# A change to a kernel

A Trainium2 kernel in raw Bass. Each change is traced through the code before it is run; then its result is given, and at the end why.

## The inputs

From the reference program:

~~~python
kernel_name = 'mk_adaln_d1_jaxref_r4_58890e'
_drawn_inputs = setup_inputs
def setup_inputs(seed: int=0):
    np.random.seed(seed)
    _w = jnp.asarray
    def _L0_attn_setup():
        import jax, jax.numpy as jnp
        import numpy as np
        B, T, EMB, HEADS = (4, 512, 256, 16)
        CHUNK = EMB // HEADS
        key = jax.random.key(seed)
        kx, kq, kk, kv, ku = jax.random.split(key, 5)
        s = CHUNK ** (-0.5)
        return {'x': jax.random.normal(kx, (B, T, EMB), jnp.float32), 'Wq': jax.random.normal(kq, (CHUNK, CHUNK), jnp.float32) * s, 'Wk': jax.random.normal(kk, (CHUNK, CHUNK), jnp.float32) * s, 'Wv': jax.random.normal(kv, (CHUNK, CHUNK), jnp.float32) * s, 'Wu': jax.random.normal(ku, (EMB, EMB), jnp.float32) * EMB ** (-0.5), 'bu': jnp.zeros((EMB,), jnp.float32)}
    _L0_attn_in = _L0_attn_setup()
    def _L0_ffn_setup():
        import jax, jax.numpy as jnp
        import numpy as np
        E = 16
        K = 4
        NG = 4
        TG = 2
        SCALE = 2.5
        NORM_TOPK = True
        H = 256
        I = 128
        SH_I = I * 2
        B, S = (2, 512)
        key = jax.random.key(seed)
        ks = jax.random.split(key, 9)
        def w(k, shape, fan_in):
            return jax.random.normal(k, shape, jnp.float32) * (1.0 / np.sqrt(fan_in))
        return {'hidden_states': jax.random.normal(ks[0], (B, S, H), jnp.float32), 'gate_w': w(ks[1], (E, H), H), 'gate_bias': jnp.zeros((E,), jnp.float32), 'Wg': w(ks[2], (E, I, H), H), 'Wu': w(ks[3], (E, I, H), H), 'Wd': w(ks[4], (E, H, I), I), 'Ws_g': w(ks[5], (SH_I, H), H), 'Ws_u': w(ks[6], (SH_I, H), H), 'Ws_d': w(ks[7], (H, SH_I), SH_I)}
    _L0_ffn_in = _L0_ffn_setup()
    _L0_c = _w((lambda *s: np.random.randn(*s).astype(np.float32) * 0.05)(1, 256))
    _L0_wmod = _w((lambda *s: np.random.randn(*s).astype(np.float32) * 0.05)(256, 6 * 256) * 256 ** (-0.5))
    _d = {'L0_attn_x': _L0_attn_in['x'], 'L0_attn_Wq': _L0_attn_in['Wq'], 'L0_attn_Wk': _L0_attn_in['Wk'], 'L0_attn_Wv': _L0_attn_in['Wv'], 'L0_attn_Wu': _L0_attn_in['Wu'], 'L0_attn_bu': _L0_attn_in['bu'], 'L0_ffn_gate_w': _L0_ffn_in['gate_w'], 'L0_ffn_gate_bias': _L0_ffn_in['gate_bias'], 'L0_ffn_Wg': _L0_ffn_in['Wg'], 'L0_ffn_Wu': _L0_ffn_in['Wu'], 'L0_ffn_Wd': _L0_ffn_in['Wd'], 'L0_ffn_Ws_g': _L0_ffn_in['Ws_g'], 'L0_ffn_Ws_u': _L0_ffn_in['Ws_u'], 'L0_ffn_Ws_d': _L0_ffn_in['Ws_d'], 'L0_c': _L0_c, 'L0_wmod': _L0_wmod}
    _x0 = _d['L0_attn_x']
    _d['L0_attn_x'] = jax.random.normal(jax.random.fold_in(jax.random.key(seed), 1), (1, 4096, 256), dtype=_x0.dtype)
    del _x0
    return _d
def setup_inputs(seed=0):
    import zlib
    import numpy as np
    out = dict(_drawn_inputs(seed))
    spreads = {'L0_attn_bu': (0.0, 0.1), 'L0_ffn_gate_bias': (0.0, 0.1)}
    factors = {}
    for name, (base, spread) in spreads.items():
        noise = np.random.default_rng([zlib.crc32(name.encode()), seed]).standard_normal(out[name].shape)
        drawn = base * np.exp(spread * noise) if base else spread * noise
        out[name] = jnp.asarray(drawn.astype(out[name].dtype))
    for name, factor in factors.items():
        out[name] = (out[name] * factor).astype(out[name].dtype)
    return out
~~~

## The kernel

This version passes the check below. Parts that the changes do not touch are left out, as marked.

~~~python
import itertools
from contextlib import ExitStack
import concourse.bass as bass
from concourse import mybir
F32 = mybir.dt.float32
F32R = mybir.dt.float32r
BF16 = mybir.dt.bfloat16
I32 = mybir.dt.int32
ALU = mybir.AluOpType
ACT = mybir.ActivationFunctionType
AX_X = mybir.AxisListType.X
P = 128
T = 4096
D = 256
H = 16
C = D // H
NS = D // P
NT = T // P
BW = 512
NB = T // BW
TPB = BW // P
# ... lines 22 to 25 left out
HG = H // NG4
# ... lines 27 to 33 left out
TG = 2
RSCALE = 2.5
I = 128
SHARED = 2
U = SHARED + E
EARLY = 4
WU = 2 * NS * I + D
EPG = E // NG
XW = D + E + NG
NTILES = (T * TG + NG * (BW - 1)) // BW
FILLS = (NG * T + BW) // P
# ... lines 45 to 52 stand in the diff
def row_of_ones(eng, t, slot, g):
    row = RG * g + ROWS
    return eng.dma_start(t["K"][slot][row:row + 1, :, :].rearrange("a p (m n) -> a (p m) n", n=BW).bitcast(F32),
# ... lines 56 to 60 left out
def load_k_part(eng, t, d, G, ab, part, c0, c1, which):
    rows = d["ks"][part % 2, HG * C * G:HG * C * (G + 1), c0:c1]
    r0 = RG * ab + C * part
    eng.dma_start(t["K"][G % 2][r0:r0 + C, :, c0:c1].bitcast(F32),
                  rows.rearrange("(p g c) n -> g c p n", g=2, c=C)[ab]).then_inc(which, 16)
def load_q(eng, t, d, n):
    G, j = BLOCKS[n]
    for ab in range(2):
        for part in range(3):
            rows = d["qs"][part // 2, HG * C * G:HG * C * (G + 1), j * BW:(j + 1) * BW]
            r0 = RG * ab + C * part
            eng.dma_start(t["Q"][r0:r0 + C, n % QR, :, :].bitcast(F32),
                          rows.rearrange("(p g c) n -> g c p n", g=2, c=C)[ab]).then_inc(t["s_q"][n % QR], 16)
def stored(eng, t, c):
    eng.wait_ge(t["s_store"][c % 4], 16 * (c // 4 + 1))
def prepare(nc, t, d):
    with ExitStack() as ctx:
        def sb(name, shape, dt):
            return ctx.enter_context(nc.sbuf_tensor(name, shape, dt))
        def sem(name):
            return ctx.enter_context(nc.semaphore(name))
# ... lines 82 to 94 left out
        xn = sb("xn", [P, 2, TPB, D], F32)
        stats = sb("stats", [P, NT, 6], F32)
        mv = sb("mv", [P, NT, 2], F32)
        ve = sb("ve", [P, NT], F32)
        rstd = sb("rstd", [P, NT], F32)
# ... lines 100 to 105 left out
        tp = [ctx.enter_context(nc.psum_tensor(f"tp{i}", [P, BW], F32)) for i in range(2)]
# ... lines 107 to 116 left out
        s_grow, s_bc, s_ve, s_rstd, s_xn = sem("ga_row"), sem("ga_bcast"), sem("ve"), sem("rstd"), sem("xn")
        s_ones, s_wide = sem("ones_row"), sem("silu_c_wide")
        s_tp, s_hT, s_wbd = sem("transposed"), sem("hT_ready"), sem("wbd_ready")
# ... lines 120 to 123 left out
        with nc.Block() as block:
# ... lines 125 to 151 left out
            def _(pool):
# ... lines 153 to 168 left out
                def power(g):
                    pool.wait_ge(s_ve, g + 1)
                    c0, c1 = g * GT, (g + 1) * GT
                    pool.tensor_tensor(rstd[:, c0:c1], ve[:, c0:c1], half[:, c0:c1], ALU.pow).then_inc(s_rstd, 1)
                    pool.wait_ge(s_rstd, g + 1)
# ... lines 174 to 212 left out
                    yield dve.tensor_copy(t["modB"][:, 0, :], modr[:, 0:D])
                    yield dve.tensor_scalar(t["modB"][:, 1, :], modr[:, D:2 * D], 1.0, None, ALU.add)
# ... lines 215 to 365 left out
PAIRS = HG // 2
# ... lines 367 to 369 left out
S_RING = 2
# ... lines 371 to 380 left out
BLOCKS = [(G, j) for G in range(NG4) for j in (range(NB) if G % 2 == 0 else range(NB - 1, -1, -1))]
STEPS = [(G, j, k) for G, j in BLOCKS for k in key_order(j)]
# ... lines 383 to 388 left out
def halves(s):
    c0 = query_start(*STEPS[s][1:])
    return [(max(c0, h), h + BW // 2) for h in (0, BW // 2) if c0 < h + BW // 2]
PIECES_BEFORE = [sum(len(halves(i)) for i in range(s)) for s in range(len(STEPS) + 1)]
DIAGONALS_BEFORE = [sum(k >= TPB * j for G, j, k in STEPS[:s]) for s in range(len(STEPS) + 1)]
# ... lines 394 to 418 stand in the diff
            at += 5.5
            work += [(at, "RD", g)]
            work += [(at + 0.5 + 0.6 * i, "SC", divmod(i + TG * CHAINS[0][0], TG)) for i in range(TG * CHAINS[0][1])]
    return work
def attention_order():
    jobs = []
    for n, (G, j) in enumerate(BLOCKS):
        own = [(n, p, r, c, BW if c < j else (r + 1) * P) for r in range(TPB) for c in range(j + 1)
# ... lines 427 to 430 left out
    def target(now):
        for (s0, c0), (s1, c1) in zip(marks, marks[1:]):
            if now < s1:
                return c0 + (c1 - c0) * max(0.0, now - s0) / (s1 - s0)
        return marks[-1][1]
    pieces = [(s, h) for s in range(len(STEPS)) for h in range(len(halves(s)))]
    events, turned, closed, due = [], [], [], []
    ring, sent, asked, weighed = [0], [0], [0], [0]
# ... lines 439 to 445 left out
    def scores(now, most=len(jobs)):
# ... lines 447 to 459 left out
    def closing(now):
        before = len(events)
# ... lines 462 to 465 left out
        while closed and closed[0][0] <= now:
# ... lines 467 to 470 left out
            if G == NG4 - 1 and j >= NB - INSIDE:
                due.extend(follow_up(now, j))
                due.sort(key=lambda x: x[0])
        return 1 if len(events) > before and now >= FIRST[NB] else len(jobs)
# ... lines 475 to 480 stand in the diff
                ring[0] += 1
            taken = kind in ON_VECTOR
            events.append((kind, e))
        return taken and target(now) - sent[0] < BEHIND
# ... lines 485 to 500 left out
    for s, (G, j, k) in enumerate(STEPS):
# ... lines 502 to 522 left out
        for u, at in enumerate(LATE_AT):
# ... lines 524 to 529 left out
        for u, at in enumerate(cut_at, NX):
# ... lines 531 to 548 left out
        if not project(s + 1):
            scores(s + 1, most)
    weigh(len(STEPS), len(pieces))
# ... lines 552 to 558 stand in the diff
    with ExitStack() as ctx:
        def sb(name, shape, dt):
            return ctx.enter_context(nc.sbuf_tensor(name, shape, dt))
        def sem(name):
            return ctx.enter_context(nc.semaphore("at_" + name))
# ... lines 564 to 566 left out
        rt = t["routing"]
# ... lines 568 to 576 left out
        S = [ctx.enter_context(nc.psum_tensor(f"S{i}", [P, 2, BW], F32)) for i in range(S_RING)]
# ... lines 578 to 580 left out
        s_k = [None] + [sem(f"k{G}_in") for G in range(1, NG4)]
        s_q = t["s_q"]
        s_m = [sem(f"m_in{i}") for i in range(2)]
        s_ones, s_zero = t["s_ones"], sem("o_zero")
        s_full, s_free, s_nm = sem("s_full"), sem("s_free"), sem("nm_full")
        s_st, s_exp, s_pv, s_od, s_y = sem("st_full"), sem("exp_done"), sem("pv_done"), sem("od_done"), sem("y_chain")
        s_tri = sem("triangle_cleared")
        s_pad, s_pads = sem("pad_made"), sem("pads_out")
        s_wl, s_wp, s_ws = sem("w_in"), sem("w_parts"), sem("w_out")
# ... lines 590 to 592 left out
        for kind, e in events:
# ... lines 594 to 600 left out
            def need(name, which, value):
                if value > reached.get(name, 0):
                    reached[name] = value
                    eng.wait_ge(which, value)
# ... lines 605 to 607 left out
        with nc.Block() as block:
# ... lines 609 to 866 left out
            def _(dve):
# ... lines 868 to 871 left out
                for kind, e in events:
                    if kind == "S":
# ... lines 874 to 877 left out
                        a, step = TPB * p + r, PAIRS * TPB
# ... lines 879 to 893 left out
                    elif kind == "YO":
# ... lines 895 to 902 left out
                        dve.tensor_tensor(
# ... lines 904 to 906 left out
                            ALU.mult).then_inc(s_free, 1)
                    elif kind == "GS":
                        scale_wu(dve, t)
                    elif kind == "PT":
                        need("full", s_full, e[0] + 1)
                        dve.tensor_copy(t["yT"][:, :, :], S[e[0] % S_RING][:, :, :]).then_inc(s_free, 1)
                    elif kind == "PP":
                        need("full", s_full, e[0] + 1)
                        residual(dve, t, e[1], S[e[0] % S_RING]).then_inc(s_free, 1)
                    elif kind == "VA":
# ... lines 917 to 923 stand in the diff
                    elif kind == "PL":
                        slot_l, (b, i) = e
                        need("full", s_full, slot_l + 1)
                        dve.tensor_copy(rt["scores"][:, TPB * b + i:TPB * b + i + 2, :],
# ... lines 928 to 930 left out
                        if i:
                            dve.nop().then_inc(rt["s_lg"], 1)
                    elif kind == "RT":
                        g, times = e
                        if steps is None:
                            need("sig", rt["s_sig"], g + 1)
                            dve.wait_ge(rt["s_bias"], 16)
# ... lines 938 to 940 left out
                    elif kind == "CN":
# ... lines 942 to 944 left out
                        dve.tensor_copy(rt["counted"][:, 0:2 * CHAINS[g][1] * NG],
                                        S[slot_c % S_RING][:, 0, 0:2 * CHAINS[g][1] * NG]).then_inc(s_free, 1)
                        need("free", s_free, slot_c + 1)
                        steps = place_rows(dve, t, g, rt["counted"])
                    elif kind == "RD":
                        run_chain(dve, t, steps, 99)
                        steps, rt["open"] = None, []
                        dve.nop().then_inc(rt["s_rows"], 1)
def row_space(whole, nc, buf):
    at = [0]
# ... lines 955 to 958 left out
    def sem(name):
        return whole.enter_context(nc.semaphore(name))
# ... lines 961 to 963 left out
    yT, hn = (take(NS * BW).rearrange("p (s n) -> p s n", n=BW) for _ in range(2))
# ... lines 965 to 967 left out
    rows = take(NT * TG, I32).rearrange("p (n k) -> p n k", k=TG)
# ... lines 969 to 981 left out
    return dict(routing=r, yT=yT, hn=hn, wu=wu, token=token, rows=rows, tile_g=tile_g, tile_unit=tile_unit,
                tile_row=tile_row, tile_cw=tile_cw)
def routing_space(buf):
# ... lines 985 to 989 left out
    r, at = {}, 0
# ... lines 991 to 1005 left out
def place_in_order(b):
    return ROW_ORDER.index(b)
def x_of(t, b):
    return t["routing"]["x"][place_in_order(b) % XR]
def rows_of(t, b):
    return t["xe"][:, TPB * b:TPB * b + TPB, 0:D]
def linked(eng, t, name, ins):
    r = t["routing"]
    r["steps"][name] += 1
    ins.then_inc(r[name], 1)
    eng.wait_ge(r[name], r["steps"][name])
# ... lines 1017 to 1021 left out
def load_unit(sp, t, d, u):
    sp.dma_start(t["units"][:, u, :, :].rearrange("p a n -> p (a n)").bitcast(F32),
                 d["parts"][u].rearrange("p a n -> p (a n)")).then_inc(t["s_w"][0 if u < SHARED else 1], 16)
# ... lines 1025 to 1038 left out
    link(pool.tensor_copy(r["earlier"], r["every"]))
# ... lines 1040 to 1053 left out
def power(pool, t, b):
    r, o = t["routing"], place_in_order(b)
    pool.wait_ge(r["s_ve"], o + 1)
    pool.tensor_tensor(r["rstd"][:, o % 2, :], r["ve"][:, o % 2, :], r["half"], ALU.pow).then_inc(r["s_rstd"], 1)
# ... lines 1058 to 1066 left out
def scatter_tile(pool, t, d, n, k):
    pool.indirect_dma_start(d["lists"], bass.IndirectOffsetOnAxis(ap=t["rows"][:, n, k:k + 1], axis=0),
                            t["xe"][:, n, :], None).then_inc(t["s_sent"], 16)
def turn_rows(pe, t, rows, out):
    for s in range(NS):
        for i in range(TPB):
            ins = pe.transpose(out[:, s, i * P:(i + 1) * P], rows[:, i, s * P:(s + 1) * P], t["identf"][:, :])
    return ins
# ... lines 1075 to 1087 left out
def scale_wu(dve, t):
    r = t["routing"]
    dve.wait_ge(r["s_wu"], 16)
    for s in range(NS):
        dve.tensor_tensor(t["wu"][:, s, :], t["wu"][:, s, :], t["gab"][:, 0:D], ALU.mult).then_inc(r["s_wus"], 1)
def residual(dve, t, b, projected):
    dve.wait_ge(t["routing"]["s_xb"], place_in_order(b) + 1)
    x = x_of(t, b)
    return dve.tensor_tensor(x, x, projected[:, :, :].rearrange("p a (i n) -> p (a i) n", n=D), ALU.add)
def variance(dve, t, b, i):
    r, o = t["routing"], place_in_order(b) % 2
    for n in range(i, i + 2):
        ins = dve.bn_stats(r["stats"][:, o, n, :], x_of(t, b)[:, n, :])
    linked(dve, t, "s_norm", ins)
    if i:
        for n in range(TPB):
# ... lines 1104 to 1122 stand in the diff
    if step == 0:
        pool.wait_ge(r["s_rstd"], o + 1)
        for i in range(TPB):
            ins = pool.tensor_scalar(rows[:, i, :], x_of(t, b)[:, i, :], r["mv"][:, o % 2, i, 0:1],
                                     r["rstd"][:, o % 2, i:i + 1], ALU.subtract, ALU.mult)
        linked(pool, t, "s_pool", ins)
    elif step == 1:
        scale = t["modB"][:, 1, :].unsqueeze(1).broadcast_to([P, TPB, D])
        linked(pool, t, "s_pool", pool.tensor_tensor(rows, rows, scale, ALU.mult))
    else:
        shift = t["modB"][:, 0, :].unsqueeze(1).broadcast_to([P, TPB, D])
        pool.tensor_tensor(rows, rows, shift, ALU.add).then_inc(r["s_xn"], 1)
# ... lines 1135 to 1137 left out
def run_chain(dve, t, steps, times):
    for ins in itertools.islice(steps, times):
        if ins is None:
            return
        linked(dve, t, "s_route", ins)
def choose(dve, t, g, from_exp):
    r = t["routing"]
    t0, n = CHAINS[g]
    score, mask = chain_scores(t, g), r["chosen"][:, t0:t0 + n, :]
# ... lines 1147 to 1151 left out
        ins = dve.memset(grank[:, :, i:i + 1], float(NG - 1 - i))
# ... lines 1153 to 1170 left out
    dve.tensor_scalar(mask, grank, float(TG) - 0.5, None, ALU.is_lt).then_inc(r["s_mask"], 1)
# ... lines 1172 to 1176 left out
        ins = dve.max(top[:, i, :], sfc[:, i, :])
# ... lines 1178 to 1181 left out
        ins = dve.match_replace(left[:, i, :], top[:, i, :], sfc[:, i, :], MASKED)
# ... lines 1183 to 1190 left out
    xe = t["xe"][:, t0:t0 + n, :]
    dve.tensor_tensor(xe[:, :, D:D + E], score, wsum.unsqueeze(2).broadcast_to([P, n, E]), ALU.mult)
    yield dve.tensor_copy(xe[:, :, D + E:XW], t["token"][:, t0:t0 + n].unsqueeze(2).broadcast_to([P, n, XW - D - E]))
def count_places(pe, t, g, out):
    r = t["routing"]
    t0, n = CHAINS[g]
    pe.wait_ge(r["s_const"], 1)
    mask = r["chosen"][:, t0:t0 + n, :].rearrange("p t e -> p (t e)")
    pe.matmul(out[:, 0:n * NG], r["earlier"], mask, start=True, stop=True)
    return pe.matmul(out[:, n * NG:2 * n * NG], r["every"], mask, start=False, stop=True, skip_group_check=True)
def place_rows(dve, t, g, counted):
    r = t["routing"]
    t0, n = CHAINS[g]
    place, both, later, a, b = (r[k][:, 0:n] for k in ("place", "both", "later", "gs", "gtmp"))
    within, sums = (counted[:, i * n * NG:(i + 1) * n * NG].rearrange("p (t e) -> p t e", e=NG) for i in range(2))
    yield dve.tensor_copy(a, sums)
    step = 1
# ... lines 1208 to 1222 left out
    rows = t["rows"][:, t0:t0 + n, :]
    dve.tensor_copy(rows[:, :, 0], both)
    yield dve.tensor_copy(rows[:, :, 1], later)
def tile_table(dve, t):
    r = t["routing"]
    over, ntile, upto4, cum, past = (r[k] for k in ("over", "ntile", "upto4", "cum", "past"))
    count = r["carry"][:, 3, :]
# ... lines 1230 to 1243 left out
    yield dve.tensor_tensor(r["skip"], r["tile_no"], r["skip"], ALU.subtract)
    yield dve.tensor_scalar(r["row_f"], r["all_g"], float(T), None, ALU.mult)
    yield dve.scalar_tensor_tensor(out=r["row_f"], in0=r["skip"], scalar=float(BW), in1=r["row_f"],
# ... lines 1247 to 1253 stand in the diff
    for q, (kind, x) in enumerate(jobs):
        n = SHARED if kind == "S" else EPG
        items += [(q, k, k == n - 1) for k in range(n)]
# ... lines 1257 to 1268 stand in the diff
        uses += rest.get(it, [])
        if ("R", q + 1) in weighed_at and weighed_at["R", q + 1] == k:
# ... lines 1271 to 1277 stand in the diff
        def sem(name):
            return ctx.enter_context(nc.semaphore("ex_" + name))
        xe, rt = t["xe"], t["routing"]
        W = t["units"]
        ctx.enter_context(nc.sbuf_tensor("units_room", [P, U, 2, WU], F32R, side="right"))
        xs = sb("xs", [P, TPB, XW], F32)
        xb = xs[:, :, 0:D]
# ... lines 1285 to 1287 left out
        late = sb("late", [P, SPACE - 2 * TPB * D - 4 * WU], F32)
        hhi = sb("hhi", [P, 2, NS, BW], F32R)
        hlo = sb("hlo", [P, 2, NS, BW], F32R)
        sg = sb("sg", [P, 2, BW], F32)
# ... lines 1292 to 1296 left out
        idt = late[:, z0 + BW + 3 * NT + 4 * (NTILES + 1):][:, 0:4 * TPB].bitcast(I32).rearrange("p (a i) -> p a i", i=TPB)
        tp = ctx.enter_context(nc.psum_tensor("tpe", [P, NS, BW], F32))
        pair = [ctx.enter_context(nc.psum_tensor(f"gate_up{i}", [P, 2, BW], F32)) for i in range(2)]
# ... lines 1300 to 1307 stand in the diff
        s_tp, s_tpf, s_hi = sem("turned"), sem("turned_read"), sem("high")
# ... lines 1309 to 1314 stand in the diff
        def sent_upto(g):
            return 16 * TG * sum(n for t0, n in CHAINS[:g + 1])
        def needs(eng):
            reached = {}
            def need(name, which, value):
                if value > reached.get(name, 0):
                    reached[name] = value
                    eng.wait_ge(which, value)
            return need
        with nc.Block() as block:
# ... lines 1325 to 1339 stand in the diff
                        need("idt", s_idt, r)
                    row = sp.value_load(t["tile_row"][0:1, r:r + 1], min_val=0, max_val=NG * T)
                    sp.dma_start(xs[:, :, :], d["lists"][bass.ds(row, BW), :].rearrange("(i p) c -> p i c", p=P)
                                 ).then_inc(s_xs, 16)
                def weights(r):
                    need("tpf", s_tpf, use_of[("C", job_of[("R", r)])] + 1)
                    sp.dma_start(d["cwt"][E * r:E * r + E, :], zw[:, :]).then_inc(s_cws, 16)
# ... lines 1347 to 1354 left out
                def store(b):
                    need("took", s_took, job_of[("S", b)] + 1)
                    rows = x_of(t, b) if b in KEPT else rows_of(t, b)
# ... lines 1358 to 1386 stand in the diff
            @block.gpsimd
            def _(pool):
                need = needs(pool)
                def copy_up(m):
                    if m == 0:
                        need("w", t["s_w"][1], 16 * E)
# ... lines 1393 to 1398 stand in the diff
                    for part in range(2):
                        pool.tensor_copy(wup[:, m % 2, part, :],
                                         W[:, SHARED + m % EPG:U - EPG + m % EPG + 1, part, :][
# ... lines 1402 to 1412 left out
                def send(r, i):
# ... lines 1414 to 1416 left out
                    for b in own:
                        need(f"out{b}", s_out[b], 16)
                    pool.indirect_dma_start(d["out_rows"], bass.IndirectOffsetOnAxis(ap=idt[:, r % 4, i:i + 1], axis=0),
# ... lines 1420 to 1437 stand in the diff
                    for k in range(TG):
                        scatter_tile(pool, t, d, n, k)
                need("table", s_table, 1)
                units = {}
# ... lines 1442 to 1465 left out
            def _(pe):
                need = needs(pe)
                def turn(q):
# ... lines 1469 to 1474 left out
                    for half in range(NS):
                        for i in range(TPB):
                            rows = xe[:, TPB * x + i, :] if kind == "S" else xs[:, i, :]
# ... lines 1478 to 1508 left out
                def down(it):
                    q, k, last = items[it]
                    need("act", s_act, it + 1)
                    before, x = jobs[q - 1]
# ... lines 1513 to 1527 left out
                                            start=(k == 0 and m == 0 and i % 2 == 0), stop=(last and m == 2),
                                            skip_group_check=True)
                    ins.then_inc(s_d, 1)
# ... lines 1531 to 1540 stand in the diff
                        ins = count_places(pe, t, x, tp[:, 0, :])
                    ins.then_inc(s_tp, 1)
                need("w", t["s_w"][0], 16 * SHARED)
# ... lines 1544 to 1552 stand in the diff
                        down(it - 1)
                    if k == 0 and q + 1 < len(jobs):
# ... lines 1555 to 1561 left out
            def _(act):
                need = needs(act)
                def high(q):
                    if q >= 2:
                        need("u", s_u, ends[q - 2])
                    for half in range(NS):
                        need("tp", s_tp, written[("T", q)] - 1 + half)
                        act.activation(hhi[:, q % 2, half, :], tp[:, half, :], ACT.Copy).then_inc(s_hi, 1)
                def collect(q):
# ... lines 1571 to 1576 stand in the diff
                        need("sc", s_sc, 16 * TPB * (x - 1))
                    for i in range(0, TPB, 2):
                        act.activation(yo[:, x % 2, i:i + 2, :], ya[:, i:i + 2, :], ACT.Copy).then_inc(s_z, 1)
                def weights(q):
                    need("tp", s_tp, written[("C", q)])
                    need("cws", s_cws, 16 * jobs[q][1])
# ... lines 1583 to 1595 stand in the diff
                        if x == tail[1]:
                            need("tpf", s_tpf, use_of[use] + 1)
                            score = chain_scores(t, 2)
                            act.activation(score, score, ACT.Sigmoid).then_inc(rt["s_sig"], 1)
                high(0)
# ... lines 1601 to 1610 stand in the diff
                    need("pr", s_pr, it + 1)
                    act.activation(ahi[:, it % 2, :], sg[:, it % 2, :], ACT.Copy).then_inc(s_ahi, 1)
# ... lines 1613 to 1620 stand in the diff
                        weights(q + 1)
                collect(len(jobs) - 1)
            @block.vector
            def _(dve):
                need = needs(dve)
# ... lines 1626 to 1631 stand in the diff
                                                ALU.subtract)
                    ins.then_inc(s_tpf, 1)
# ... lines 1634 to 1638 left out
                def take(q):
                    b = jobs[q][1]
                    need("d", s_d, ends[q])
                    if b in KEPT:
# ... lines 1643 to 1685 stand in the diff
                    need("u", s_u, it + 1)
                    up = hu[it % 2]
                    if kind == "R":
                        need(f"cwb{k}", s_cwb[k], 16 * (x + 1))
                        m = tile_items.index(it)
                        dve.tensor_tensor(up, up, cwb[:, k, :], ALU.mult).then_inc(s_cu, 1)
                        need("cu", s_cu, m + 1)
                    need("sg", s_sg, it + 1)
                    dve.tensor_tensor(sg[:, it % 2, :], sg[:, it % 2, :], up, ALU.mult).then_inc(s_pr, 1)
# ... lines 1695 to 1697 left out
                    dve.tensor_tensor(alo[:, it % 2, :], sg[:, it % 2, :], ahi[:, it % 2, :].bitcast(F32),
                                      ALU.subtract).then_inc(s_act, 1)
# ... lines 1700 to 1709 stand in the diff
    with ExitStack() as ctx:
        def sb(c, name, shape, dt):
            return c.enter_context(nc.sbuf_tensor(name, shape, dt))
# ... lines 1713 to 1718 left out
        with nc.sbuf_tensor("units", [P, U, 2, WU], F32R, side="right") as units:
# ... lines 1720 to 1727 left out
            t["modB"] = sb(mid, "modB", [P, 2, D], F32)
# ... lines 1729 to 1748 left out
def kernel(**inputs):
# ... lines 1750 to 1753 left out
    def units(w, s):
        both = _np.concatenate([s.reshape(2, I, D), w], axis=0)
# ... lines 1756 to 1770 left out
    d["x1"] = nc.dram_tensor("x1", [NB, P, TPB * D], F32).ap()
# ... lines 1772 to 1780 left out
~~~

## The check

Each version is built for the chip and then run in the instruction-level simulator with its race detector on. The run must end, and the outputs must be finite and agree with the reference within bounds. A version can fail by a data race, a semaphore race, a deadlock, NaN or inf, wrong values, a read of memory that it has not written, or a refusal by the build. The simulator fills memory that was never written with NaN and refuses most reads of bytes that still belong to an earlier tile.

## Change 1, to the kernel above

~~~diff
--- before.py
+++ after.py
@@ -45,8 +45,8 @@
 XR = 3
 ROW_ORDER = list(range(NB - 1, -1, -1))
 INSIDE = NB - 2
-CHAINS = ((5 * TPB, 3 * TPB), (2 * TPB, 3 * TPB), (0, 2 * TPB))
-CHAIN_OF = [2, 2, 1, 1, 1, 0, 0, 0]
+CHAINS = ((5 * TPB, 3 * TPB), (3 * TPB, 2 * TPB), (0, 3 * TPB))
+CHAIN_OF = [2, 2, 2, 1, 1, 0, 0, 0]
 CHAIN_BLOCKS = [[b for b in ROW_ORDER if CHAIN_OF[b] == g] for g in range(len(CHAINS))]
 KEPT = ROW_ORDER[-XR:]
 QT = 3 * TPB
@@ -394,25 +394,28 @@
 BEHIND = 1
 IN_RING = ("PT", "PP", "PX", "PL", "CN")
 ON_VECTOR = ("PT", "PP", "VA", "ND", "PX", "RT")
-SOON = [0, 0, 0.5, 5, 5, 5, 6, 6]
+SOON = [0, 0, 0.5, 4, 4, 5, 6, 6]
+ON_POOL = (4, 5, 6, 7)
 SPACE = 8064
 def follow_up(now, b):
     at = now + SOON[b]
     work = [(at, "PT", b), (at + 1.0, "PP", b), (at + 2.0, "VA", (b, 0)), (at + 3.0, "VA", (b, 2)), (at + 3.1, "PW", b)]
-    if b == CHAINS[1][0] // TPB:
-        work += [(at + 4.0, "ND", b)]
+    if b not in ON_POOL:
+        work += [(at + 4.0, "ND", (b, 0)), (at + 5.0, "ND", (b, 1))]
         at -= 2.5
     else:
         work += [(at + 4.0 + 1.2 * i, "NP", (b, i)) for i in range(3)]
-    work += [(at + 8.5, "PX", b), (at + 9.5, "PL", (b, 0)), (at + 10.5, "PL", (b, 2)), (at + 8.0, "PB", (b, 0)),
-             (at + 9.2, "PB", (b, 2))]
+    late = 99.0 if b in KEPT else 0.0
+    work += [(at + 8.0 + late, "PB", (b, 0)), (at + 9.2 + late, "PB", (b, 2))]
     if b not in KEPT:
-        work += [(at + 12.0, "XS", b), (at + 14.0, "XL", b - XR)]
+        work += [(at + 8.5, "PX", b), (at + 9.5, "PL", (b, 0)), (at + 10.5, "PL", (b, 2)),
+                 (at + 12.0, "XS", b), (at + 14.0, "XL", b - XR)]
         if b > XR:
             work += [(at + 16.0, "XB", b - XR)]
     g = CHAIN_OF[b]
-    if b == CHAINS[g][0] // TPB:
-        work += [(at + 11.0, "SG", g)] + [(at + 11.5 + i, "RT", (g, 3)) for i in range(12)]
+    if b == CHAINS[g][0] // TPB and g < 2:
+        apart = 1.0 if g == 0 else 0.5
+        work += [(at + 11.0, "SG", g)] + [(at + 11.5 + apart * i, "RT", (g, 3)) for i in range(12)]
         if g == 0:
             at += 23.5
             work += [(at, "CN", g)] + [(at + 0.5 + i, "RT", (g, 3)) for i in range(5)]
@@ -475,6 +478,8 @@
     def project(now):
         taken = False
         while due and due[0][0] <= now and not taken:
+            if due[0][1] in ON_VECTOR and target(now) - sent[0] >= 1.5 and now < len(STEPS):
+                break
             _, kind, e = due.pop(0)
             if kind in IN_RING:
                 e = (ring[0], e)
@@ -552,7 +557,7 @@
     closing(len(STEPS) + 9)
     due[:] = [x for x in due if x[1] != "RT"]
     while due:
-        project(len(STEPS) + 99)
+        project(len(STEPS) + 999)
     assert sent[0] == len(jobs) and not turned and not closed
     return events
 def attend(nc, t, d):
@@ -917,7 +922,7 @@
                         need("free", s_free, slot_of["PP", e[0]] + 1)
                         variance(dve, t, *e)
                     elif kind == "ND":
-                        normalise(dve, t, e)
+                        normalise(dve, t, *e)
                     elif kind == "PX":
                         need("full", s_full, e[0] + 1)
                         dve.tensor_copy(t["hn"][:, :, :], S[e[0] % S_RING][:, :, :]).then_inc(s_free, 1)
@@ -1104,19 +1109,21 @@
             ins = dve.bn_aggr(r["mv"][:, o, n, :], r["stats"][:, o, n, :])
         linked(dve, t, "s_norm", ins)
         dve.tensor_scalar(r["ve"][:, o, :], r["mv"][:, o, :, 1], EPS, None, ALU.add).then_inc(r["s_ve"], 1)
-def normalise(dve, t, b):
+def normalise(dve, t, b, shift):
     r, o = t["routing"], place_in_order(b)
-    dve.wait_ge(r["s_rstd"], o + 1)
     rows = rows_of(t, b)
-    for i in range(TPB):
-        ins = dve.scalar_tensor_tensor(out=rows[:, i, :], in0=x_of(t, b)[:, i, :],
-                                       scalar=r["mv"][:, o % 2, i, 0:1], in1=t["modB"][:, 1, :],
-                                       op0=ALU.subtract, op1=ALU.mult)
-    linked(dve, t, "s_norm", ins)
-    for i in range(TPB):
-        ins = dve.scalar_tensor_tensor(out=rows[:, i, :], in0=rows[:, i, :], scalar=r["rstd"][:, o % 2, i:i + 1],
-                                       in1=t["modB"][:, 0, :], op0=ALU.mult, op1=ALU.add)
-    ins.then_inc(r["s_xn"], 1)
+    if not shift:
+        dve.wait_ge(r["s_rstd"], o + 1)
+        for i in range(TPB):
+            ins = dve.scalar_tensor_tensor(out=rows[:, i, :], in0=x_of(t, b)[:, i, :],
+                                           scalar=r["mv"][:, o % 2, i, 0:1], in1=t["modB"][:, 1, :],
+                                           op0=ALU.subtract, op1=ALU.mult)
+        linked(dve, t, "s_norm", ins)
+    else:
+        for i in range(TPB):
+            ins = dve.scalar_tensor_tensor(out=rows[:, i, :], in0=rows[:, i, :], scalar=r["rstd"][:, o % 2, i:i + 1],
+                                           in1=t["modB"][:, 0, :], op0=ALU.mult, op1=ALU.add)
+        ins.then_inc(r["s_xn"], 1)
 def normalise_step(pool, t, b, step):
     r, o = t["routing"], place_in_order(b)
     rows = rows_of(t, b)
@@ -1247,7 +1254,7 @@
                                    op0=ALU.mult, op1=ALU.add)
     yield dve.tensor_scalar(t["tile_row"], r["row_f"], float(NG * T), None, ALU.min)
 def experts(nc, t, d):
-    own = [CHAINS[1][0] // TPB] + [b for b in ROW_ORDER if b != CHAINS[1][0] // TPB]
+    own = KEPT + ROW_ORDER[:-XR]
     jobs = [("S", b) for b in own] + [("R", r) for r in range(NTILES)]
     job_of = {job: q for q, job in enumerate(jobs)}
     items, ends = [], []
@@ -1257,12 +1264,11 @@
         ends.append(len(items))
     tile_items = [it for it, (q, k, last) in enumerate(items) if jobs[q][0] == "R"]
     reloaded = [b for b in own if b not in KEPT]
-    tail = [b for b in KEPT if b not in CHAIN_BLOCKS[1]]
+    tail = KEPT[1:]
     weighed_at = {("R", q + 1): 1 for q in range(len(jobs) - 1) if jobs[q + 1][0] == "R"}
-    rest = {0: [("N", 1)], 1: [("X", tail[0])], 2: [("L", tail[0])], 3: [("X", tail[1])], 4: [("L", tail[1])],
-            7: [("N", 2)]}
+    rest = {1: [("L", tail[0])], 3: [("L", tail[1])], 5: [("N", 2)]}
     finished_at = {use: it for it, some in rest.items() for use in some}
-    uses = [("T", 0)]
+    uses = [("T", 0), ("L", KEPT[0])]
     for it, (q, k, last) in enumerate(items):
         if k == 0 and q + 1 < len(jobs):
             uses.append(("T", q + 1))
@@ -1271,7 +1277,7 @@
             uses.append(("C", q + 1))
     use_of = {use: n for n, use in enumerate(uses)}
     written = {use: n + 1 + sum(x[0] == "T" for x in uses[:n + 1]) for n, use in enumerate(uses)}
-    chain_steps = 9
+    chain_steps = 12
     with ExitStack() as ctx:
         def sb(name, shape, dt):
             return ctx.enter_context(nc.sbuf_tensor(name, shape, dt))
@@ -1300,8 +1306,11 @@
         hg, hu = ([pair[i][:, w, :] for i in range(2)] for w in range(2))
         ya = ctx.enter_context(nc.psum_tensor("ya", [P, TPB, D], F32))
         ya2 = ya[:, :, :].rearrange("p (a i) n -> p a (i n)", a=2)
-        turned = [t["yT"], t["hn"]]
-        s_xs, s_xb, s_cws = sem("tile_in"), sem("base_in"), sem("cw_out")
+        turned = [t["yT"], sg[:, :, :]]
+        home = dict(zip(reloaded, (xb, x_of(t, tail[0]), x_of(t, tail[1]), x_of(t, tail[0]), x_of(t, tail[1]))))
+        before = {b: reloaded[i - 2] for i, b in enumerate(reloaded) if i >= 3}
+        s_xs, s_cws = sem("tile_in"), sem("cw_out")
+        s_xb = {b: sem(f"base_in{b}") for b in reloaded}
         s_cwb = [sem(f"cw_in{k}") for k in range(EPG)]
         s_sc, s_took = sem("rows_out"), sem("block_taken")
         s_out = [sem(f"block_out{b}") for b in range(NB)]
@@ -1309,6 +1318,7 @@
         s_u, s_d, s_sg, s_pr, s_ahi, s_act = sem("up"), sem("down"), sem("silu"), sem("product"), sem("act_high"), sem("act_low")
         s_cu, s_z, s_idt = sem("weighted_up"), sem("results_taken"), sem("tokens_taken")
         s_wu, s_wd = sem("up_copied"), sem("down_copied")
+        s_cn, s_cc, s_hn = sem("counted"), sem("counts_copied"), sem("rows_turned")
         s_yt, s_yc, s_pj, s_pd, s_table = sem("y_turned"), sem("y_copied"), sem("projected"), sem("added"), sem("table_ready")
         s_xn, s_base, s_rows = rt["s_xn"], rt["s_base"], rt["s_rows"]
         all_sent = 16 * TG * NT
@@ -1325,15 +1335,18 @@
             @block.sync
             def _(sp):
                 need = needs(sp)
-                def load_base(b):
-                    if b == reloaded[0]:
+                def load_base(i):
+                    b = reloaded[i]
+                    if i == 0:
                         need("xn", s_xn, NB)
+                    elif b in before:
+                        need("took", s_took, job_of[("S", before[b])] + 1)
                     else:
-                        need("took", s_took, job_of[("S", b)])
-                    sp.dma_start(xb, d["x1"][b].rearrange("p (i c) -> p i c", c=D)).then_inc(s_xb, 16)
+                        need(f"out{tail[i - 1]}", s_out[tail[i - 1]], 16)
+                    sp.dma_start(home[b], d["x1"][b].rearrange("p (i c) -> p i c", c=D)).then_inc(s_xb[b], 16)
                 def load_tile(r):
                     if r == 0:
-                        need("took", s_took, job_of[("S", reloaded[-1])] + 1)
+                        need("took", s_took, job_of[("S", reloaded[0])] + 1)
                         need("sent", t["s_sent"], all_sent)
                     else:
                         need("tp", s_tp, written[("C", job_of[("R", r - 1)])])
@@ -1358,29 +1371,29 @@
                     sp.dma_start(d["out"][TPB * b:TPB * b + TPB, :, :].rearrange("i p c -> p i c"),
                                  rows).then_inc(s_out[b], 16)
                 units = iter(range(EARLY, U))
-                for u in itertools.islice(units, 3):
-                    load_unit(sp, t, d, u)
-                load_base(reloaded[0])
-                for u in itertools.islice(units, 3):
-                    load_unit(sp, t, d, u)
-                for q, b in enumerate(own):
-                    if b == tail[0]:
+                def load_units(n):
+                    for u in itertools.islice(units, n):
+                        load_unit(sp, t, d, u)
+                load_units(3)
+                load_base(0)
+                load_units(2)
+                for i, b in enumerate(KEPT):
+                    store(b)
+                    load_units(2)
+                    if i:
+                        load_base(i)
+                for i, b in enumerate(reloaded[:-1]):
+                    if i == 3:
                         need("table", s_table, 1)
                         load_tile(0)
-                        break
                     store(b)
-                    if 0 < q < len(reloaded):
-                        load_base(reloaded[q])
-                    for u in itertools.islice(units, 2):
-                        load_unit(sp, t, d, u)
-                for u in units:
-                    load_unit(sp, t, d, u)
+                    load_units(2)
+                    if 0 < i < 3:
+                        load_base(i + 2)
                 for r in range(NTILES):
-                    if r == 0:
-                        store(tail[0])
                     weights(r)
                     if r == 0:
-                        store(tail[1])
+                        store(reloaded[-1])
                 need("sc", s_sc, 16 * TPB * NTILES)
                 for b in own:
                     need(f"out{b}", s_out[b], 16)
@@ -1393,6 +1406,7 @@
                         need("xbase", s_base, NB)
                         need("out", s_out[own[0]], 16)
                         need("tp", s_tp, written[("L", tail[1])])
+                        need("pj", s_pj, 2)
                     if m >= 2:
                         need("u", s_u, tile_items[m - 2] + 1)
                     unit = units[m // EPG]
@@ -1420,18 +1434,19 @@
                                             yo[:, r % 2, i, :], None, bounds_check=T - 1, oob_is_err=False,
                                             compute_op=ALU.add).then_inc(s_sc, 16)
                 biased(pool, t, tail[1])
-                for b in tail:
-                    power(pool, t, b)
-                    for step in range(3):
-                        normalise_step(pool, t, b, step)
                 need("rows", s_rows, 2)
                 need("sent", t["s_sent"], sent_upto(0))
-                for n in range(CHAINS[1][0], sum(CHAINS[1])):
-                    for k in range(TG):
+                second = itertools.product(range(CHAINS[1][0], sum(CHAINS[1])), range(TG))
+                for b in tail:
+                    for n, k in itertools.islice(second, 3):
                         scatter_tile(pool, t, d, n, k)
+                    power(pool, t, b)
                 need("pj", s_pj, 1)
                 for b, i in itertools.product(tail, (0, 2)):
                     base(pool, t, b, i, t["yT"][:, 0, :].rearrange("p (i n) -> p i n", n=D))
+                need("sg", s_sg, finished_at[("L", tail[1])] + 2)
+                for n, k in second:
+                    scatter_tile(pool, t, d, n, k)
                 need("rows", s_rows, 3)
                 need("sent", t["s_sent"], sent_upto(1))
                 for n in range(CHAINS[2][0], sum(CHAINS[2])):
@@ -1531,10 +1546,8 @@
                 def finish_row_block(use):
                     kind, x = use
                     need("tpf", s_tpf, use_of[use])
-                    if kind == "X":
-                        need("xn", s_xn, place_in_order(x) + 1)
-                        ins = turn_rows(pe, t, xe[:, TPB * x:TPB * x + TPB, :], tp)
-                    elif kind == "L":
+                    if kind == "L":
+                        need("hn", s_hn, KEPT.index(x) + 1)
                         ins = logits(pe, t, tp, range(TPB))
                     else:
                         need("mask", rt["s_mask"], x + 1)
@@ -1544,9 +1557,13 @@
                 turn(0)
                 for out, b in zip((ya2, pair[1]), tail):
                     turn_rows(pe, t, t["y"][:, TPB * b:TPB * b + TPB, :], out).then_inc(s_yt, 1)
+                need("mask", rt["s_mask"], 2)
+                count_places(pe, t, 1, pair[0][:, 0, :]).then_inc(s_cn, 1)
+                need("cc", s_cc, 1)
                 for i, out in enumerate((pair[0], ya2)):
                     need("yc", s_yc, i + 1)
                     project_rows(pe, t, out, turned[i]).then_inc(s_pj, 1)
+                finish_row_block(("L", KEPT[0]))
                 for it, (q, k, last) in enumerate(items):
                     up(it)
                     if it:
@@ -1571,6 +1588,7 @@
                     kind, x = jobs[q]
                     need("d", s_d, ends[q])
                     if x == 0:
+                        need("took", s_took, len(own))
                         for b in tail:
                             need(f"out{b}", s_out[b], 16)
                     if x >= 2:
@@ -1583,13 +1601,14 @@
                     if jobs[q][1] == 0:
                         need("pj", s_pj, 2)
                     act.activation(zw, tp[0:E, 0, :], ACT.Copy).then_inc(s_tpf, 1)
+                def keep_turned(q):
+                    if q:
+                        need("tp", s_tp, written[("L", KEPT[q - 1])])
+                    need("tp", s_tp, written[("T", q)])
+                    act.activation(t["hn"], tp[:, :, :], ACT.Copy).then_inc(s_hn, 1)
                 def finish_row_block(use):
                     kind, x = use
-                    if kind == "X":
-                        need("tp", s_tp, written[use])
-                        need("pj", s_pj, 2)
-                        act.activation(t["hn"], tp[:, :, :], ACT.Copy).then_inc(s_tpf, 1)
-                    elif kind == "L":
+                    if kind == "L":
                         need("tp", s_tp, written[use])
                         act.activation(rt["scores"][:, TPB * x:TPB * x + TPB, :], tp[:, 0, 0:TPB * E].rearrange(
                             "p (i n) -> p i n", n=E), ACT.Copy).then_inc(s_tpf, 1)
@@ -1601,10 +1620,13 @@
                 for i, out in enumerate((ya2, pair[1][:, :, :])):
                     need("yt", s_yt, i + 1)
                     act.activation(turned[i], out, ACT.Copy).then_inc(s_yc, 1)
-                high(1)
+                keep_turned(0)
+                finish_row_block(("L", KEPT[0]))
                 for it, (q, k, last) in enumerate(items):
                     need("u", s_u, it + 1)
                     need("act", s_act, it - 1)
+                    if it < 2:
+                        need("pj", s_pj, 2)
                     act.activation(sg[:, it % 2, :], hg[it % 2], ACT.Silu).then_inc(s_sg, 1)
                     if it >= 2:
                         need("d", s_d, it - 1)
@@ -1613,8 +1635,10 @@
                     if k == 0:
                         if q and jobs[q - 1][0] == "R":
                             collect(q - 1)
-                        if 0 < q < len(jobs) - 1:
+                        if q < len(jobs) - 1:
                             high(q + 1)
+                        if q + 1 < len(KEPT):
+                            keep_turned(q + 1)
                     for use in rest.get(it, []):
                         finish_row_block(use)
                     if weighed_at.get(("R", q + 1)) == k:
@@ -1626,6 +1650,8 @@
                 def low(q):
                     if q >= 2:
                         need("u", s_u, ends[q - 2])
+                    if q < len(KEPT):
+                        need("hn", s_hn, q + 1)
                     for half in range(NS):
                         need("hi", s_hi, NS * q + half + 1)
                         ins = dve.tensor_tensor(hlo[:, q % 2, half, :], tp[:, half, :], hhi[:, q % 2, half, :],
@@ -1643,43 +1669,44 @@
                         need("base", s_base, place_in_order(b) + 1)
                         ins = dve.tensor_tensor(x_of(t, b), x_of(t, b), ya[:, :, :], ALU.add)
                     else:
-                        need("xb", s_xb, 16 * (reloaded.index(b) + 1))
+                        need(f"xb{b}", s_xb[b], 16)
                         need("sent", t["s_sent"], sent_upto(CHAIN_OF[b]))
-                        ins = dve.tensor_tensor(rows_of(t, b), xb, ya[:, :, :], ALU.add)
+                        ins = dve.tensor_tensor(rows_of(t, b), home[b], ya[:, :, :], ALU.add)
                     ins.then_inc(s_took, 1)
                 def at_least(it):
                     while now[0] < it:
                         yield None
-                def placed(g):
-                    yield from at_least(finished_at[("N", g)])
-                    need("tp", s_tp, written[("N", g)])
+                def placed(g, which, count, counts):
+                    need(which, count, written.get(("N", g), 1))
                     n = 2 * CHAINS[g][1] * NG
-                    yield dve.tensor_copy(rt["counted"][:, 0:n], tp[:, 0, 0:n])
-                    dve.nop().then_inc(s_tpf, 1)
+                    yield dve.tensor_copy(rt["counted"][:, 0:n], counts[:, 0:n])
+                    dve.nop().then_inc(s_cc if g == 1 else s_tpf, 1)
                     yield from place_rows(dve, t, g, rt["counted"])
                     dve.nop().then_inc(s_rows, 1)
-                def last_chain():
+                def second_chain():
                     need("sig", rt["s_sig"], 2)
                     for steps in rt["open"] or [choose(dve, t, 1, True)]:
                         yield from steps
-                    yield from placed(1)
+                def last_chain():
                     yield from at_least(finished_at[("L", tail[1])])
                     need("sig", rt["s_sig"], 3)
                     yield from choose(dve, t, 2, False)
-                    yield from placed(2)
+                    yield from at_least(finished_at[("N", 2)])
+                    yield from placed(2, "tp", s_tp, tp[:, 0, :])
                     yield from tile_table(dve, t)
                     dve.nop().then_inc(s_table, 1)
                 chain, now = last_chain(), [-1]
-                run_chain(dve, t, chain, 8)
+                run_chain(dve, t, second_chain(), 99)
                 low(0)
-                run_chain(dve, t, chain, 12)
+                run_chain(dve, t, placed(1, "cn", s_cn, pair[0][:, 0, :]), 99)
                 for i, (b, out) in enumerate(zip(tail, (pair[0], ya2))):
                     need("pj", s_pj, i + 1)
                     residual(dve, t, b, out).then_inc(s_pd, 1)
                     need("pd", s_pd, i + 1)
                     for n in (0, 2):
                         variance(dve, t, b, n)
-                low(1)
+                for shift in range(2):
+                    normalise(dve, t, tail[0], shift)
                 for it, (q, k, last) in enumerate(items):
                     kind, x = jobs[q]
                     now[0] = it
@@ -1700,10 +1727,13 @@
                     if k == 0:
                         if q and jobs[q - 1][0] == "S":
                             take(q - 1)
-                        if 0 < q < len(jobs) - 1:
+                        if q < len(jobs) - 1:
                             low(q + 1)
                             if jobs[q + 1][0] == "R":
                                 tokens(jobs[q + 1][1])
+                    if it == 0:
+                        for shift in range(2):
+                            normalise(dve, t, tail[1], shift)
                     if kind == "S":
                         run_chain(dve, t, chain, 99 if it == len(own) * SHARED - 1 else chain_steps)
 def build(nc, d):
~~~

### Trace

1. The hunks in order.
- CHAINS becomes ((20,12),(12,8),(0,12)), with CHAIN_OF to match. KEPT stays [2,1,0].
- The schedule: ND is split in two for blocks 2 and 3, NP serves 4 to 7, PB(2) is late, PX/PL/XS serve only non-kept blocks, and a `break` holds back vector work.
- `normalise(dve, t, b, shift)` has two halves.
- experts: own=[2,1,0,7,6,5,4,3], reloaded=[7,6,5,4,3], tail=[1,0]. There are new `rest` and `uses`, and chain_steps is 12.
- `turned[1]` becomes `sg`. `home` gives reload buffers. There is one `s_xb` per block, plus `s_cn`, `s_cc`, `s_hn`.
- sync order, pool order, PE counting in `pair[0]`, ACT `keep_turned`, DVE chains and tail normalisation all change.

2. Chains. Token tiles are covered as 20..31, 12..19 and 0..11. The widest chain is still 12, so chain-sized buffers see no new maximum. For chain 1, NG=4 gives 2*8*4=64 count columns, inside one bank.

3. Schedule: can s_xn count out of order, with pool doing block 4 and DVE block 3? `normalise` for 3 waits `r["s_rstd"], o + 1` = 5. That increment is by pool's `power(3)`, queued after NP(4,2): G=3 walks j downwards, and block 3 closes many steps after 4, with equal SOON. `due` is sorted, and the `break` delays without reordering. Blocks 3, 2, 1, 0 then all increment from DVE. The count stays in block order.

4. Could DVE's `variance(2)` overwrite `mv` slot 1 while pool still reads it for block 4 (o=3)? PX(4) lies between them in DVE's list, and its transposed rows depend on block 4's finished normalisation. For slot 0, PX(5) precedes VA(3) similarly. `power(1)` and `power(0)` reuse rstd slots only after s_ve 7 and 8, which DVE raises after its ND(3) and ND(2).

5. End of schedule: PB(2) is put 99 late; `project(len(STEPS) + 999)` drains it, and the break needs `now < len(STEPS)`, so the flush cannot stall. RT leftovers are dropped, but SG stays, giving s_sig 2. `second_chain` takes up `rt["open"]` or starts afresh.

6. uses begins T0, L2, T1, L1, T2, L0, T3, N2. `written` is 2, 3, 5, 6, 8, 9, 11, 12; `use_of` is 0..7. Each use raises s_tpf once: `low` for T, ACT for L, DVE's nop for N2. Is ACT's extra read of `tp` in `keep_turned` covered? `low` has `need("hn", s_hn, q + 1)` for q<3 before it reads or raises s_tpf. The same wait keeps the ACT and DVE reads of these banks apart.

7. Before the loop. PE: turn(0), two turns into ya2 and pair[1], mask 2, counts into pair[0], cc, projections, L2. ACT: high(0), the two copies, hn 1, L2. DVE: second_chain (sig 2), low(0), placed(1), residuals, variances, normalise(1). low(0) waits hn 1, which needs only PE's turns, not the counts. placed(1) waits cn 1, which needs mask, already raised. Its copy is `linked` before the cc nop, so projection into pair[0] follows the read. No cycle.

8. `sg` as a projection operand: [P,2,512] F32, the shape of yT. ACT writes it from pair[1]; PE reads it after yc 2. Could Silu overwrite it early? `if it < 2: need("pj", s_pj, 2)` closes both halves.

9. hn: `keep_turned(1)` waits written[L2]=3 and T1=5; `keep_turned(2)` waits 6 and 8. PE's logits wait hn 1, 2, 3. Readers and writers alternate. Pool's copy_up waits for L0 and now explicitly for pj 2.

10. Item 0: DVE does product and low(1), then normalise(0). T1 needs block 1, normalised before the loop. T2 at it=2 needs block 0, normalised at it=0. Does `turn` wait for xn? Its opening lines are left out. No tail-specific wait is visible after removal of X, so this is the main residue.

11. Pool: rows 2, three scatters, power(1), three scatters, power(0). Power waits on ve from DVE, which has already raised rows 2. The ten remaining scatters wait sg 5, and ACT reaches item 4 after take(2) and take(1) at most, whose base needs pool has issued. No cycle. `take(4)` waits sent_upto(1)=640 at it=14.

12. Pool's `base` on the tail now follows a DVE normalisation. Is x changed in place before DVE has read it? The body of `base` is left out. Block 2 was previously normalised on DVE and had PB on pool, so this combination already existed; where the wait sits is unseen.

13. Reloads: 7 uses xb, 6 and 4 slot 0, 5 and 3 slot 1. Loads 6 and 5 wait out1 and out0; loads 4 and 3 wait took of 6 and 5. Sync issues load 6 after store(1) (took at it=4), load 5 after store(0) (it=6), load 4 after store(6) (it=10), load 3 after store(5) (it=12). They are consumed at it=10, 12, 14, 16. load_tile(0) waits took of 7, which frees xb. No load waits on its own consumer. Separate semaphores remove the shared-count hazard which the Trainium skill's DMA page describes.

14. yo's first write gains `need("took", s_took, len(own))`, so blocks 4 and 3 have been consumed from slots 0 and 1, if yo lies there. Units: 3+2+6+2+1 = 14 = 18-4, all loaded.

15. Last chain: sig 3 after L0 at it=3. Sigmoid covers blocks 0, 1, 2, whose logits ACT has written, with s_tpf reaching use_of+1. PE's N2 at it=5 waits mask 3. DVE runs 12 steps at each of items 3, 4 and 5, 36 in all, the budget that chain 0's twelve RT events of three give. DVE does not need PE's item 6 first. N2's tpf 7 is met by low(3) at it=4.

16. The DVE operands in `normalise` are SBUF tensors with pointer scalars, as before. Semaphores grow by seven; the full count cannot be formed.

17. Weighing: no printed line gives a fault. The riskiest access is PE and pool touching tail rows and x after DVE's normalisation, resting on unseen waits in `turn` and `base`. The riskiest printed access, the reuse of `tp`, is closed by `need("hn", s_hn, q + 1)`. The forecast is a pass; a data race on the tail would be the likeliest failure.

Verdict before the run: it passes the check (chance of passing: 71 in 100).

### Result

The version passed the check.

## Why change 1 passed

A near version failed with a data race:

~~~text
PsumBankConflict: PSUM bank conflict (core 0): Activation READ(tpe) and the earlier DVE READ(tpe) both use PSUM bank 0, partitions 0-31, and nothing orders them: the earlier instruction is DVE instruction #1654 and engine Activation is only synchronized with DVE instructions through #1653.
Prior Instruction I-31264 : DVE TensorTensor wait:S[ex_high]>=1 out=[dt.float32r@hlo_set:[[2048, 128], [1, 512]]] in=[dt.float32@tpe_set:[[1024, 128], [1, 512]], dt.float32r@hhi_set:[[2048, 128], [1, 512]]] op=AluOpType.subtract 
[cut]
~~~

From that version to this one:

~~~diff
--- before.py
+++ after.py
@@ -1651,4 +1651,6 @@
                     if q >= 2:
                         need("u", s_u, ends[q - 2])
+                    if q < len(KEPT):
+                        need("hn", s_hn, q + 1)
                     for half in range(NS):
                         need("hi", s_hi, NS * q + half + 1)
~~~

The tight spot is `tpe`. For each of the first three jobs ACT reads the turned rows twice: `high(q)`, then the new `keep_turned(q)`, which copies `tp[:, :, :]` into `t["hn"]`. DVE's `low(q)` reads the same banks, and `need("hi", s_hi, NS * q + half + 1)` orders it only after `high`, not after the later copy.

The near version lacked exactly `if q < len(KEPT):` / `need("hn", s_hn, q + 1)`. Its message names DVE's subtract, waiting only `S[ex_high]>=1`, against an unordered Activation READ of `tpe`, bank 0, partitions 0-31. The wait value of 1 and the `hlo`/`hhi` operands match the first half of `low(0)`. The Activation instruction is cut; likely it is `keep_turned(0)`.

The deciding rule is in the message and agrees with the Trainium skill's PSUM page: two engines must not use one bank and quadrant at once, two reads included. With the wait, `low(q)` starts after the copy has raised `s_hn`. Because `low` raises `s_tpf` afterwards, PE's next use of `tp`, which waits on `s_tpf`, also follows both readers. The guard stops at `len(KEPT)`, 3, the number of `keep_turned` calls. No chip run is shown.

The trace in hindsight. The forecast was right. Step 6 decided it: it asked whether ACT's extra read of `tp` is covered and closed it with `need("hn", s_hn, q + 1)`, for the bank conflict as well as for `s_tpf`; the near run reports just that conflict without the line. Step 17 named the same access and line. 

Steps 10 and 12 left open the waits at the start of `turn` and in `base`, which are left out; step 14 left open where `yo` lies. The pass settles these for the simulated run only, without showing which line closes them. Step 16's full semaphore count is likewise settled only by the build accepting it.

To carry over. When a change gives a PSUM tile a second reader on another engine, check that the first reader's wait covers the new read and not just the older one, since two reads of one bank and quadrant also conflict.
